# A change to a kernel

A Trainium2 kernel in raw Bass. Each change is traced through the code before it is run; then its result is given, and at the end why.

## The inputs

From the reference program:

~~~python
kernel_name = 'mk_early_fusion_d1_tok_img256_r4_b49295'
~~~

The reference program's inputs, by name, type and shape:

~~~text
x: float32 [8, 64, 56, 56]
txt: float32 [8, 128, 64]
L0_tok_W1: float32 [576, 64]
L0_tok_b1: float32 [64]
L0_tok_W2: float32 [64, 576]
L0_tok_b2: float32 [576]
L0_tok_W3: float32 [576, 64]
L0_tok_b3: float32 [64]
L0_attn_Wq: float32 [64, 64]
L0_attn_Wk: float32 [32, 64]
L0_attn_Wv: float32 [32, 64]
L0_attn_Wo: float32 [64, 64]
L0_ffn_attention_mask: float32 [8, 1, 1, 1024]
L0_ffn_wr: float32 [64, 1]
L0_ffn_br: float32 [1]
L0_ffn_w1: float32 [64, 256]
L0_ffn_b1: float32 [256]
L0_ffn_w2: float32 [256, 64]
L0_ffn_b2: float32 [64]
~~~

## The kernel

This version passes the check below. Parts that the changes do not touch are left out, as marked.

~~~python
from contextlib import ExitStack
import concourse.bass as bass
from concourse import mybir
ALU = mybir.AluOpType
ACT = mybir.ActivationFunctionType
F32 = mybir.dt.float32
BF16 = mybir.dt.bfloat16
U32 = mybir.dt.uint32
AX_X = mybir.AxisListType.X
P = 128
TILE = 512
B, C, H, W = 8, 64, 56, 56
IMG = H * W
TXT = 128
S = IMG + TXT
NH, KV, HD = 8, 4, 8
GROUPS = 2
GH = NH // GROUPS
GKV = KV // GROUPS
KB = -(-S // P)
QB = TILE // P
Q_TILES = [(0, TILE // 2)] + [(t0, min(TILE, S - t0)) for t0 in range(TILE // 2, S, TILE)]
QT = len(Q_TILES)
VW = 32
HEAD_ROWS = 6 * HD
HALF = 64
MAX_PARTS = 2
MASKS = 5
Q_TERM = (0, 0, 0, 1, 1, 2)
K_TERM = (0, 1, 2, 0, 1, 0)
P_RING = 3
S_RING = 3
M_RING = 2
O_RING = 4
AHEAD = 6
STEP_B = 2
PAIRS = B // 2
KS = 3
SHIFTS = KS * KS
UNITS_T = 2 * KS
TEXT_AT = 3
PH, PW = H + 2, W + 2
IMG_ROWS = 8
CT = IMG_ROWS * W
CTILES = H // IMG_ROWS
PARTS = 3
TERMS = len(Q_TERM)
VB = 8
V_PARTS = -(-KB // VB)
EPS = 1e-5
GATE_RING = 4
# ... lines 52 to 57 stand in the diff
TILES = [(t0, min(TILE, S - t0)) for t0 in range(0, S, TILE)]
ALL_TILES = [(q, t0, w) for q in range(PAIRS) for t0, w in TILES]
def tokens(nc, x, txt, conv_w, conv_b, proj_w, tables, h0_out, q_terms, k_terms, v_blocks):
    w1p, w1b, w2p, w2b, w3p, w3b = conv_w
    b1, b2, b3 = conv_b
    wq, wq_turned, wk, wk_turned, wv = proj_w
    centre, mean, cos, sin, identity = tables
    with ExitStack() as ctx:
        def sbuf(name, shape, dt=F32):
            return ctx.enter_context(nc.sbuf_tensor(name, shape, dt))
        def psum(name, shape):
            return ctx.enter_context(nc.psum_tensor(name, shape, F32))
        def sem(name):
            return ctx.enter_context(nc.semaphore(name))
        x_both = sbuf("x_both", [P, PH, PW])
        x_taps = sbuf("x_taps", [P, 2, PH, PW])
        txt_in = sbuf("txt_in", [TXT, P])
        w1p_sb = sbuf("w1p_sb", [P, KS, C])
        w1b_sb = sbuf("w1b_sb", [P, KS, P])
        w2p_sb = sbuf("w2p_sb", [P, KS, P])
        w2b_sb = sbuf("w2b_sb", [P, KS, P])
        w3p_sb = sbuf("w3p_sb", [P, KS, C])
        w3b_sb = sbuf("w3b_sb", [P, KS, P])
        wq_sb = sbuf("wq_sb", [P, 2, P])
        wk_sb = sbuf("wk_sb", [P, 2, C])
        wv_sb = sbuf("wv_sb", [P, C])
        b1_sb = sbuf("b1_sb", [P, 1])
        b2_sb = sbuf("b2_sb", [P, UNITS_T])
        b3_sb = sbuf("b3_sb", [P, 1])
        centre_sb = sbuf("centre_sb", [P, P])
        mean_sb = sbuf("mean_sb", [P, P])
        ident_sb = sbuf("ident_sb", [P, P])
        cos_sb = sbuf("cos_sb", [P, S])
        sin_sb = sbuf("sin_sb", [P, S])
        h1 = sbuf("h1", [P, 2, CT])
        gate = sbuf("gate", [P, GATE_RING, CT])
        gated = sbuf("gated", [P, GATE_RING, CT])
        h0 = sbuf("h0", [P, S])
        square = sbuf("square", [P, CT])
        std = sbuf("std", [P, CT])
        rstd = sbuf("rstd", [P, CT])
        eps_sb = sbuf("eps_sb", [P, 1])
        normed = sbuf("normed", [P, S])
        rot = sbuf("rot", [P, 4, CT])
        full = sbuf("full", [P, 2, CT])
        rest = sbuf("rest", [P, 2, CT])
        q_st = sbuf("q_st", [P, 2, PARTS, CT], BF16)
        k_st = sbuf("k_st", [C, 2, PARTS, CT], BF16)
        v_st = sbuf("v_st", [P, 2, GROUPS, KB, GKV, VW])
        hidden_ps = psum("hidden_ps", [P, TILE])
        gate_ps = psum("gate_ps", [P, 2, TILE])
        token_ps = psum("token_ps", [P, TILE])
        norm_ps = psum("norm_ps", [P, 2, TILE])
        proj_ps = psum("proj_ps", [P, 2, TILE])
        w1_loaded = sem("hidden_weights_loaded")
        w2_loaded = sem("gate_weights_loaded")
        w3_loaded = sem("token_weights_loaded")
        norm_loaded = sem("centre_and_mean_loaded")
        proj_loaded = sem("projection_weights_loaded")
        ident_loaded = sem("identity_loaded")
        tables_loaded = sem("rotary_tables_loaded")
        txt_loaded = sem("text_loaded")
        piece_loaded = [sem(f"rows{n}_loaded") for n in range(CTILES)]
        values_set = sem("value_ones_set")
        hidden_ready = sem("hidden_ready")
        h1_ready = sem("h1_ready")
        gate_ready = sem("gate_ready")
        sigmoid_ready = sem("sigmoid_ready")
        gated_ready = sem("gated_ready")
        gated_used = sem("gated_used")
        token_ready = sem("token_ready")
        h0_ready = sem("h0_ready")
        h0_stored = [sem(f"h0_{n}_stored") for n in range(CTILES + 1)]
        centred = sem("centred")
        squared = sem("squared")
        var_ready = sem("var_ready")
        eps_set = sem("eps_set")
        std_ready = sem("std_ready")
        rstd_ready = sem("rstd_ready")
        normed_ready = sem("normed_ready")
# ... lines 138 to 199 left out
        slot_of = {op: n for n, op in enumerate(slots)}
# ... lines 201 to 216 left out
        def store_parts(sp, m):
            pair, t0, w, _ = POST[m]
            for part, ready in enumerate((high_ready, mid_ready, low_ready)):
# ... lines 220 to 260 left out
        def value_products(pe, n_tile):
            for pair, v in values_at(n_tile):
                n = slot_of[("v", pair, v)]
                pe.wait_ge(proj_used, n - 1)
                for i, kb in enumerate(V_GROUPS[v]):
# ... lines 266 to 269 left out
        def activation_stage(act, m, stage):
# ... lines 271 to 284 left out
            else:
                if m >= 2 and stage == 2:
                    act.wait_ge(parts_stored[m % 2], 16 * 2 * TERMS * (m // 2))
                for i, (rows, st) in enumerate(((P, q_st), (C, k_st))):
# ... lines 289 to 291 left out
        def vector_stage(dve, m, stage):
            _, t0, w, _ = POST[m]
            if stage == 1:
# ... lines 295 to 297 left out
                nc.vector.tensor_tensor(normed[:, t0:t0 + w], norm_ps[:, 0, 0:w], rstd[:, 0:w],
                                        ALU.mult).then_inc(normed_ready, 1)
            else:
# ... lines 301 to 303 left out
                for turned, table in enumerate((cos_sb, sin_sb)):
# ... lines 305 to 308 left out
                    nc.vector.tensor_tensor(rot[0:rows, 2 * (stage - 2) + turned, 0:w],
                                            proj_ps[0:rows, n % 2, 0:w], table[0:rows, t0:t0 + w],
                                            ALU.mult).then_inc(proj_used, 1)
# ... lines 312 to 334 left out
        def sum_and_rest(pool, m):
            _, t0, w, _ = POST[m]
            for i, rows in enumerate((P, C)):
# ... lines 338 to 341 left out
                nc.gpsimd.tensor_tensor(full[0:rows, i, 0:w], rot[0:rows, 2 * i, 0:w],
                                        rot[0:rows, 2 * i + 1, 0:w], ALU.add).then_inc(full_ready, 1)
            for i, (rows, st) in enumerate(((P, q_st), (C, k_st))):
# ... lines 345 to 351 left out
            for i, (rows, st) in enumerate(((P, q_st), (C, k_st))):
# ... lines 353 to 355 left out
        with nc.Block(no_gpsimd_drain=True) as block:
# ... lines 357 to 532 left out
            def _(dve):
                def take_up(idx, t0, w, pair):
# ... lines 535 to 539 left out
                    else:
                        nc.vector.tensor_scalar(h0[:, t0:t0 + w], token_ps[:, 0:w], b3_sb[:], None,
                                                ALU.add).then_inc(h0_ready, 1)
# ... lines 543 to 546 left out
                def gating(n, s):
# ... lines 548 to 556 left out
                    nc.vector.tensor_tensor(gated[:, g % GATE_RING].rearrange("p (h w) -> p h w", h=IMG_ROWS),
                                            gate[:, g % GATE_RING].rearrange("p (h w) -> p h w", h=IMG_ROWS),
                                            taps, ALU.mult).then_inc(gated_ready, 1)
# ... lines 560 to 588 left out
def attention(nc, q_terms, k_terms, v_blocks, masks, heads_out):
    with ExitStack() as ctx:
        def sbuf(name, shape, dt):
            return ctx.enter_context(nc.sbuf_tensor(name, shape, dt))
        def sem(name):
            return ctx.enter_context(nc.semaphore(name))
# ... lines 595 to 606 left out
        scores = ctx.enter_context(nc.psum_tensor("scores", [P, S_RING, TILE], F32))
        max_scores = ctx.enter_context(nc.psum_tensor("max_scores", [P, M_RING, GKV, TILE], F32))
        out_acc = ctx.enter_context(nc.psum_tensor("out_acc", [P, TILE], F32))
# ... lines 610 to 673 left out
        STEPS = [(u, j) for u, (g, t) in enumerate(UNITS) for j in range(-(-(begin[t] + width[t]) // P))]
        DIAGONAL = [k for k, (u, j) in enumerate(STEPS) if j * P >= begin[UNITS[u][1]]]
        first_step = [min(k for k, (v, j) in enumerate(STEPS) if v == u) for u in range(NU)] + [len(STEPS)]
# ... lines 677 to 699 left out
        for u in range(AHEAD, LAST):
            n = len(MAX_OPS[u])
            start = place[u] - place[AHEAD]
            timed += [(start + (complete[u] - start) * (m + 1) / n, op) for m, op in enumerate(MAX_OPS[u])]
# ... lines 704 to 751 left out
        def maximum_reductions(dve, order, base):
            slot_of = {op: n for n, op in enumerate(order)}
            chained = [0]
            def link(ins):
                chained[0] += 1
                ins.then_inc(chain, 1)
                dve.wait_ge(chain, chained[0])
            for n, op in enumerate(order):
# ... lines 760 to 786 left out
                counts = [key_chunks(t, i) for i in range(blocks)]
                for c in sorted(set(counts)):
                    i, k = counts.index(c), counts.count(c)
                    link(nc.vector.tensor_reduce(row_max[:, u % 2, i:i + k],
# ... lines 791 to 793 left out
                link(nc.vector.tensor_copy(high, row_max[:, u % 2, 0:blocks]))
# ... lines 795 to 811 left out
        with nc.Block(no_gpsimd_drain=True) as block:
            @block.tensor
            def _(pe):
                for n, op in enumerate(first_order):
# ... lines 816 to 830 left out
        with nc.Fori(0, B // STEP_B) as step:
            with nc.Block(no_gpsimd_drain=True) as block:
                @block.sync
                def _(sp):
                    def store(u):
                        g, t = UNITS[u]
                        sp.wait_ge(o_copied, u + 1)
                        for s in range(GH):
                            head = g * GH + 2 * (s % GKV) + s // GKV
                            sp.dma_start(heads_out[STEP_B * step + u // BU, head][:, begin[t]:begin[t] + width[t]],
                                         out_sb[VW * s:VW * s + HD + 1, u % O_RING, 0:width[t]]).then_inc(o_stored[u % O_RING], 16)
                    def reload(u):
                        g, t = UNITS[u]
                        sp.wait_ge(s_ready, GH * first_step[u + 1])
                        load_queries(sp, (STEP_B * step + u // BU + 1) & (B - 1), g, t,
                                     unit_loaded[u] if u < len(unit_loaded) else next_loaded)
                    load_keys(sp, STEP_B * step + 1, 1, keys_loaded[1])
                    for _, kind, u in transfers:
# ... lines 849 to 853 left out
                        if (kind, u) == (1, BU - 1):
                            sp.wait_ge(p_used, first_step[BU])
                            load_keys(sp, (STEP_B * step + STEP_B) & (B - 1), 0, keys_loaded[0])
# ... lines 857 to 865 left out
                def _(pool):
                    for k in DIAGONAL:
# ... lines 868 to 870 left out
                        for p in range(2):
                            pool.wait_ge(p_ready, GH * k + GKV * (p + 1))
                            block_probs = probs[0:keys, k % P_RING, GKV * p:GKV * (p + 1), o:o + keys]
                            nc.gpsimd.affine_select(block_probs, block_probs, [[0, GKV], [1, keys]], ALU.is_ge, 0.0,
                                                    base=0, channel_multiplier=-1).then_inc(p_masked, 1)
                @block.scalar
                def _(act):
# ... lines 878 to 883 left out
                    for k, (u, j) in enumerate(STEPS):
# ... lines 885 to 889 left out
                        for s in range(GH):
                            act.wait_ge(s_ready, GH * k + s + 1)
                            nc.scalar.activation(probs[0:keys, k % P_RING, s, o:width[t]],
                                                 scores[0:keys, (GH * k + s) % S_RING, o:width[t]], ACT.Exp,
                                                 scale=float(HD) ** -0.5).then_inc(p_ready, 1)
# ... lines 895 to 970 left out
def inverse_sums(nc, heads_out, inverse):
    with ExitStack() as ctx:
        sums = ctx.enter_context(nc.sbuf_tensor("sums", [P, B, NH * S // P], F32))
        inv = ctx.enter_context(nc.sbuf_tensor("inv", [P, B, NH * S // P], F32))
        loaded = [ctx.enter_context(nc.semaphore(f"sums{b}_loaded")) for b in range(B)]
        done = ctx.enter_context(nc.semaphore("sums_inverted"))
        stored = ctx.enter_context(nc.semaphore("inverses_stored"))
        with nc.Block(no_gpsimd_drain=True) as block:
            @block.sync
            def _(sp):
                per = P // NH
                for b in range(B):
                    sp.dma_start(sums[:, b, :], heads_out[b, :, HD].rearrange("h (c n) -> h c n", c=per)).then_inc(loaded[b], 16)
# ... lines 984 to 988 left out
            def _(dve):
                for b in range(B):
                    dve.wait_ge(loaded[b], 16)
                    nc.vector.reciprocal(inv[:, b], sums[:, b]).then_inc(done, 1)
def second_half(nc, heads_out, inverse, h0_in, wo, wr, br, tables, ff_w, ff_b, y_all, total_all, weights_out):
# ... lines 994 to 996 left out
    with ExitStack() as ctx:
        def sbuf(name, shape, dt=F32):
            return ctx.enter_context(nc.sbuf_tensor(name, shape, dt))
        def psum(name, shape):
            return ctx.enter_context(nc.psum_tensor(name, shape, F32))
        def sem(name):
            return ctx.enter_context(nc.semaphore(name))
# ... lines 1004 to 1032 left out
        loaded = [sem(f"tile_loaded{n}") for n in range(RING)]
# ... lines 1034 to 1052 left out
        def tile_in(m):
            return m % RING, loaded[m % RING], 16 * 3 * (m // RING + 1)
        with nc.Block(no_gpsimd_drain=True) as block:
            @block.sync
            def _(sp):
                def load(m):
# ... lines 1059 to 1064 left out
                    sp.dma_start(heads[:, r, 0:w], two[:, 0:HD, t0:t0 + w]).then_inc(loaded[r], 16)
                    ones = inverse[2 * q:2 * q + 2].rearrange("b h s -> (b h) s")[:, None, t0:t0 + w]
                    sp.dma_start(inv[:, r, 0:w], ones.to_broadcast([2 * NH, HD, w])).then_inc(loaded[r], 16)
                    sp.dma_start(h0[:, r, 0:w], h0_in[q][:, t0:t0 + w]).then_inc(loaded[r], 16)
# ... lines 1069 to 1077 left out
                for m, (q, t0, w) in enumerate(ALL_TILES):
# ... lines 1079 to 1170 left out
                    for e in range(2):
                        act.wait_ge(hidden_ready, 4 * m + 2 * half + e + 1)
                        if m >= 2:
                            act.wait_ge(y_ready, m - 1)
                        nc.scalar.activation(hidden[:, m % 2, half, e, 0:w], hidden_ps[:, e, 0:w], ACT.Gelu_apprx_tanh,
                                             bias=b1_sb[:, half:half + 1]).then_inc(gelu_ready, 1)
                act.wait_ge(const_in, 16 * CONSTS)
                act.wait_ge(eps_set, 1)
                squares(0)
                for m in range(NT + 1):
                    if m < NT:
                        deviation(m)
                    if m >= 1:
                        gelu(m - 1, 0)
                    if m + 1 < NT:
                        squares(m + 1)
                    if m >= 1:
                        gelu(m - 1, 1)
            @block.gpsimd
            def _(pool):
                def multiply(m):
                    w = ALL_TILES[m][2]
                    r, landed, count = tile_in(m)
                    pool.wait_ge(landed, count)
                    if m >= 2:
                        pool.wait_ge(proj_ready, m - 1)
                    nc.gpsimd.tensor_tensor(attn[:, m % 2, 0:w], heads[:, r, 0:w], inv[:, r, 0:w],
                                            ALU.mult).then_inc(attn_ready, 1)
                def add(m):
                    q, t0, w = ALL_TILES[m]
                    pool.wait_ge(normed_ready, m + 1)
                    nc.gpsimd.tensor_tensor(total_all[:, q, t0:t0 + w], normed[:, m % RING, 0:w], h2[:, m % RING, 0:w],
                                            ALU.add).then_inc(total_ready, 1)
                multiply(0)
                multiply(1)
                for m in range(NT):
                    if m + 2 < NT:
                        multiply(m + 2)
                    if m >= 1:
                        add(m - 1)
                add(NT - 1)
            @block.vector
            def _(dve):
                def residual(m):
                    w = ALL_TILES[m][2]
                    dve.wait_ge(proj_ready, m + 1)
                    r, landed, count = tile_in(m)
                    dve.wait_ge(landed, count)
                    if m >= RING:
                        dve.wait_ge(total_ready, m - RING + 1)
                        dve.wait_ge(centred, m - RING + 1)
                    nc.vector.tensor_tensor(h2[:, r, 0:w], proj_ps[:, 0:w], h0[:, r, 0:w], ALU.add).then_inc(h2_ready, 1)
                def take_up(m):
                    q, t0, w = ALL_TILES[m]
                    dve.wait_ge(y_ready, m + 1)
                    nc.vector.tensor_scalar(y_all[:, q, t0:t0 + w], y_ps[:, 0:w], b2_sb[:], None, ALU.add).then_inc(y_set, 1)
                def weigh(m):
                    w = ALL_TILES[m][2]
                    dve.wait_ge(router_ready, m + 1)
                    if m >= RING:
                        dve.wait_ge(router_out[m % RING], 16 * (m // RING))
                    nc.vector.tensor_scalar(router[:, m % RING, 0:w], router_ps[:, 0:w], br_sb[:], None, ALU.add).then_inc(router_set, 1)
                nc.vector.memset(eps_sb[:], EPS).then_inc(eps_set, 1)
                dve.wait_ge(const_in, 16 * CONSTS)
                residual(0)
                residual(1)
                for m in range(NT + 2):
                    if m < NT:
                        w = ALL_TILES[m][2]
                        dve.wait_ge(std_ready, m + 1)
                        nc.vector.reciprocal(rstd[:, m % 2, 0:w], std[:, m % 2, 0:w]).then_inc(rstd_ready, 1)
                        dve.wait_ge(rstd_ready, m + 1)
                        if m >= RING:
                            dve.wait_ge(router_ready, m - RING + 1)
                            dve.wait_ge(total_ready, m - RING + 1)
                        nc.vector.tensor_tensor(normed[:, m % RING, 0:w], centred_ps[:, m % 2, 0:w], rstd[:, m % 2, 0:w],
                                                ALU.mult).then_inc(normed_ready, 1)
                    if m + 2 < NT:
                        residual(m + 2)
                    if m >= 2:
# ... lines 1251 to 1257 stand in the diff
        def sem(name):
            return ctx.enter_context(nc.semaphore(name))
        I32 = mybir.dt.int32
        w = sbuf("weights", [P, SPAN])
        v = sbuf("signed_weights", [P, SPAN])
        ones_block = sbuf("batch_sum_sb", [P, P])
        before_block = sbuf("batch_before_sb", [P, P])
        flags = sbuf("flags", [P, SPAN])
        equal = sbuf("equal", [P, SPAN])
        above = sbuf("above", [P, SPAN])
# ... lines 1268 to 1305 stand in the diff
            def _(dve):
                steps = [0]
                def link(ins):
                    steps[0] += 1
                    ins.then_inc(chain, 1)
# ... lines 1311 to 1336 stand in the diff
                                                    op0=ALU.is_le, op1=ALU.mult))
                link(nc.vector.tensor_tensor(above[:], above[:], flags[:], ALU.add))
                nc.vector.tensor_tensor(chosen[:], w[:], above[:], ALU.mult).then_inc(counted, 1)
def apply_chosen(nc, y_all, total_all, chosen_in, identity, out):
    with ExitStack() as ctx:
        def sbuf(name, shape, dt=F32):
            return ctx.enter_context(nc.sbuf_tensor(name, shape, dt))
        def sem(name):
            return ctx.enter_context(nc.semaphore(name))
        ident_sb = sbuf("ident3_sb", [P, P])
        chosen = sbuf("chosen3", [P, PAIRS, S])
        scaled = sbuf("scaled3", [P, 2, TILE])
        final = sbuf("final3", [P, 2, TILE])
        turned = sbuf("turned3", [P, RING, 2, RUN, C])
        turned_ps = ctx.enter_context(nc.psum_tensor("turned3_ps", [P, 4, RUN, P], F32))
        ident_in = sem("ident3_loaded")
        loaded = [sem(f"chosen{n}_loaded") for n in range(2 * PAIRS)]
        scaled_ready = sem("scaled_ready")
        final_ready = sem("final_ready")
        turned_ready = sem("turned3_ready")
        turned_set = sem("turned3_set")
        stored = [sem(f"out3_{r}_stored") for r in range(RING)]
        NT = len(ALL_TILES)
        def stored_by(m, r):
            return 16 * 2 * len(range(r, m, RING))
        MIDDLE = 4 * TILE
        with nc.Block(no_gpsimd_drain=True) as block:
            @block.sync
            def _(sp):
                for q in range(PAIRS):
                    for part, (a, b) in enumerate(((0, MIDDLE), (MIDDLE, S))):
                        for e in range(2):
                            row = chosen_in[2 * q + e:2 * q + e + 1, a:b]
                            sp.dma_start(chosen[e * C:(e + 1) * C, q, a:b],
                                         row.to_broadcast([C, b - a])).then_inc(loaded[2 * q + part], 16)
                    if q == 0:
                        sp.dma_start(ident_sb[:], identity).then_inc(ident_in, 16)
                for m, (q, t0, w) in enumerate(ALL_TILES):
                    r = m % RING
                    sp.wait_ge(turned_set, m + 1)
                    for e in range(2):
                        sp.dma_start(out[2 * q + e, t0:t0 + w].rearrange("(p k) c -> p (k c)", k=RUN),
                                     turned[0:w // RUN, r, e].rearrange("p k c -> p (k c)")).then_inc(stored[r], 16)
                for r in range(RING):
                    sp.wait_ge(stored[r], stored_by(NT, r))
            @block.vector
            def _(dve):
                for m, (q, t0, w) in enumerate(ALL_TILES):
                    dve.wait_ge(loaded[2 * q + (t0 >= MIDDLE)], 16 * 2)
                    nc.vector.tensor_tensor(scaled[:, m % 2, 0:w], y_all[:, q, t0:t0 + w], chosen[:, q, t0:t0 + w],
                                            ALU.mult).then_inc(scaled_ready, 1)
                    dve.wait_ge(scaled_ready, m + 1)
                    if m >= 2:
                        dve.wait_ge(turned_ready, m - 1)
                    nc.vector.tensor_tensor(final[:, m % 2, 0:w], scaled[:, m % 2, 0:w], total_all[:, q, t0:t0 + w],
                                            ALU.add).then_inc(final_ready, 1)
            @block.tensor
            def _(pe):
                pe.wait_ge(ident_in, 16)
                for m, (q, t0, w) in enumerate(ALL_TILES):
                    pe.wait_ge(final_ready, m + 1)
                    if m >= 4:
                        pe.wait_ge(turned_set, m - 3)
                    for k in range(RUN):
                        last = nc.tensor.transpose(turned_ps[0:w // RUN, m % 4, k], final[:, m % 2, k:w:RUN], ident_sb[:])
                    last.then_inc(turned_ready, 1)
            @block.scalar
            def _(act):
                for m, (q, t0, w) in enumerate(ALL_TILES):
                    r = m % RING
                    act.wait_ge(turned_ready, m + 1)
                    if m >= RING:
                        act.wait_ge(stored[r], stored_by(m, r))
                    rows = w // RUN
                    nc.scalar.copy(turned[0:rows, r].rearrange("p e k c -> p k e c"),
                                   turned_ps[0:rows, m % 4].rearrange("p k (e c) -> p k e c", e=2)).then_inc(turned_set, 1)
def program(nc, a, out):
    def scratch(name, shape, dt=F32):
        return nc.dram_tensor(name, shape, dt, kind="Internal").ap()
    h0 = scratch("h0_dram", (PAIRS, P, S))
    q_terms = scratch("q_terms_dram", (B, NH, HEAD_ROWS, S), BF16)
    k_terms = scratch("k_terms_dram", (B, KV, HEAD_ROWS, S), BF16)
    v_blocks = scratch("v_blocks_dram", (B, GROUPS, P, KB * GKV * VW))
    heads = scratch("heads_dram", (B, NH, HD + 1, S))
    inverse = scratch("inverse_dram", (B, NH, S))
    weights = scratch("weights_dram", (B, S))
    chosen = scratch("chosen_dram", (B, S))
    tokens(nc, a["x"], a["txt"], (a["w1p"], a["w1b"], a["w2p"], a["w2b"], a["w3p"], a["w3b"]),
           (a["b1"], a["b2"], a["b3"]),
           (a["wq"], a["wq_turned"], a["wk"], a["wk_turned"], a["wv"]),
           (a["centre"], a["mean"], a["cos"], a["sin"], a["identity"]), h0, q_terms, k_terms, v_blocks)
    attention(nc, q_terms, k_terms, v_blocks, a["masks"], heads)
    inverse_sums(nc, heads, inverse)
# ... lines 1430 to 1436 stand in the diff
    def two(w):
        k, m = w.shape
        o = np.zeros((2 * k, 2 * m), w.dtype)
        o[:k, :m] = w
        o[k:, m:] = w
        return o
    def taps_in(w):
        return np.ascontiguousarray(np.stack([np.concatenate([w[:, KS * r], w[:, KS * r + 1]], 0) for r in range(KS)], 1).reshape(P, KS * C))
    def taps_out(w):
        rows = np.stack([np.concatenate([w[:, KS * r], w[:, KS * r + 1]], 1) for r in range(KS)], 1).reshape(C, KS * P)
        return np.concatenate([rows, rows], 0)
    def third_tap(w):
        return np.ascontiguousarray(np.stack([two(w[:, KS * r + 2]) for r in range(KS)], 1).reshape(P, KS * P))
    def both_halves(rows):
        return np.concatenate([rows, rows], 0)
    def both(b):
        return np.ascontiguousarray(np.concatenate([b.reshape(C, -1)] * 2, 0))
    turn = np.arange(NH * HD).reshape(NH, 2, HD // 2)[:, ::-1].reshape(NH * HD)
    wq, wk, wv = i["L0_attn_Wq"], i["L0_attn_Wk"], i["L0_attn_Wv"]
    inv_freq = (1.0 / 10000.0 ** (np.arange(0, HD, 2, dtype=np.float32) / np.float32(HD))).astype(np.float32)
    angle = np.outer(np.arange(S, dtype=np.float32), inv_freq).astype(np.float32)
    angle = np.concatenate([angle, angle], -1)
    sign = np.where(np.arange(HD) < HD // 2, -1, 1).astype(np.float32)
    mean = two(np.full((C, C), 1 / C, np.float32))
    w1, w3 = (i[n].reshape(C, SHIFTS, C) for n in ("L0_tok_W1", "L0_tok_W3"))
    w2 = i["L0_tok_W2"].reshape(C, C, SHIFTS).transpose(0, 2, 1)
    b2 = i["L0_tok_b2"].reshape(C, SHIFTS)
    x_rows = np.zeros((B * C, PH * PW + 4), np.float32)
    x_rows[:, :PH * PW] = np.pad(i["x"], ((0, 0), (0, 0), (1, 1), (1, 1))).reshape(B * C, PH * PW)
    x_rows = x_rows.reshape(PAIRS, P, PH * PW + 4)
    at = np.arange(P)
    after = np.where(at[:, None] > at[None, :], -3e38, 0).astype(np.float32)
    same = at[:, None] // ROWS_PER_BATCH == at[None, :] // ROWS_PER_BATCH
    return {
        "x": x_rows,
        "txt": i["txt"].reshape(PAIRS, 2, TXT, C),
        "w1p": taps_in(w1), "w1b": third_tap(w1),
        "w2p": taps_out(w2), "w2b": third_tap(w2),
        "w3p": taps_in(w3), "w3b": third_tap(w3),
        "b1": both(i["L0_tok_b1"]),
        "b2": np.ascontiguousarray(np.concatenate(
            [np.concatenate([b2[:, 0::KS], b2[:, 1::KS]], 0), np.concatenate([b2[:, 2::KS]] * 2, 0)], 1)),
        "b3": both(i["L0_tok_b3"]),
        "wq": two(wq.T),
        "wq_turned": two(wq[turn].T),
        "wk": two(wk.T),
        "wk_turned": two(wk[turn[:KV * HD]].T),
        "wv": two(wv.T),
        "wo": two(i["L0_attn_Wo"].T),
        "wr": two(i["L0_ffn_wr"]),
        "br": np.concatenate([i["L0_ffn_br"].reshape(1, 1)] * 2, 0),
        "ff_w1": np.concatenate([i["L0_ffn_w1"]] * 2, 0),
        "ff_w2": np.ascontiguousarray(i["L0_ffn_w2"].reshape(2, P, C).transpose(1, 0, 2).reshape(P, 2 * C)),
        "ff_b1": np.ascontiguousarray(i["L0_ffn_b1"].reshape(2, P).T),
        "ff_b2": both(i["L0_ffn_b2"]),
        "centre": np.eye(P, dtype=np.float32) - mean,
        "mean": mean,
        "cos": np.ascontiguousarray(np.tile(np.cos(angle).T, (P // HD, 1))),
        "sin": np.ascontiguousarray(np.tile((np.sin(angle) * sign).T, (P // HD, 1))),
        "identity": np.eye(P, dtype=np.float32),
# ... lines 1497 to 1502 stand in the diff
def kernel(**inputs):
    import numpy as np
    import concourse.bacc as bacc
    from concourse.bass_utils import run_bass_kernel_spmd
    nc = bacc.Bacc("TRN2", target_bir_lowering=False, num_devices=1)
    arrays, aps = {}, {}
    for name, array in arranged({k: np.asarray(v) for k, v in inputs.items()}).items():
        arrays["in_" + name] = np.ascontiguousarray(array)
        aps[name] = nc.dram_tensor("in_" + name, array.shape, mybir.dt.from_np(array.dtype), kind="ExternalInput").ap()
    out = nc.dram_tensor("out_0", (B, S, C), F32, kind="ExternalOutput").ap()
    program(nc, aps, out)
    r = run_bass_kernel_spmd(nc, [arrays], core_ids=[0])
    return r.results[0]["out_0"]
~~~

## The check

Each version is built for the chip and then run in the instruction-level simulator with its race detector on. The run must end, and the outputs must be finite and agree with the reference within bounds. A version can fail by a data race, a semaphore race, a deadlock, NaN or inf, wrong values, a read of memory that it has not written, or a refusal by the build. The simulator fills memory that was never written with NaN and refuses most reads of bytes that still belong to an earlier tile.

## Change 1, to the kernel above

~~~diff
--- before.py
+++ after.py
@@ -52,6 +52,9 @@
 TOP = S // 2 - 1
 ROWS_PER_BATCH = P // B
 SPAN = S // ROWS_PER_BATCH
+BITS, DIGIT = 31, 2
+DIGITS = [(max(0, top - DIGIT), min(DIGIT, top)) for top in range(BITS, 0, -DIGIT)]
+WAYS = (1 << DIGIT) - 1
 FF = 4 * C
 RING = 4
 RUN = TILE // P
@@ -1251,7 +1254,7 @@
                         take_up(m - 2)
                     if 1 <= m <= NT:
                         weigh(m - 1)
-def select(nc, weights_in, batch_sum, batch_before, chosen_out):
+def select(nc, weights_in, batch_sum, batch_before, digit_steps, chosen_out):
     with ExitStack() as ctx:
         def sbuf(name, shape, dt=F32):
             return ctx.enter_context(nc.sbuf_tensor(name, shape, dt))
@@ -1268,38 +1271,44 @@
         rank = sbuf("rank", [P, SPAN])
         zeros = sbuf("zeros", [P, SPAN])
         chosen = sbuf("chosen", [P, SPAN])
-        count = sbuf("count", [P, 2])
+        count = sbuf("count", [P, WAYS])
         level = sbuf("level", [P, 1], I32)
-        trial = sbuf("trial", [P, 1], I32)
-        keep = sbuf("keep", [P, 1], I32)
+        steps_sb = sbuf("digit_steps_sb", [P, len(DIGITS), WAYS], I32)
+        trial = sbuf("trial", [P, WAYS], I32)
+        way_flags = sbuf("way_flags", [P, WAYS, SPAN])
+        kept = sbuf("kept", [P, WAYS])
+        digit = sbuf("digit", [P, 1])
+        step = sbuf("digit_step", [P, 1], I32)
         positive = sbuf("positive", [P, 1])
         sign = sbuf("sign", [P, 1])
         wanted = sbuf("wanted", [P, 1])
         threshold = sbuf("threshold", [P, 1])
         room = sbuf("room", [P, 1])
-        count_ps = ctx.enter_context(nc.psum_tensor("count_ps", [P, 2], F32))
+        count_ps = ctx.enter_context(nc.psum_tensor("count_ps", [P, WAYS], F32))
         loaded = sem("weights_in")
         chain = sem("select_steps")
         counted = sem("counted")
         summed = sem("summed")
         stored = sem("chosen_stored")
-        BITS = 31
+        ROUNDS = len(DIGITS)
         with nc.Block(no_gpsimd_drain=True) as block:
             @block.sync
             def _(sp):
                 sp.dma_start(w[:], weights_in.rearrange("b (c n) -> (b c) n", c=ROWS_PER_BATCH)).then_inc(loaded, 16)
                 sp.dma_start(ones_block[:], batch_sum).then_inc(loaded, 16)
                 sp.dma_start(before_block[:], batch_before).then_inc(loaded, 16)
-                sp.wait_ge(counted, BITS + 3)
+                sp.dma_start(steps_sb[:].rearrange("p r k -> p (r k)"), digit_steps).then_inc(loaded, 16)
+                sp.wait_ge(counted, ROUNDS + 3)
                 sp.dma_start(chosen_out.rearrange("b (c n) -> (b c) n", c=ROWS_PER_BATCH), chosen[:]).then_inc(stored, 16)
                 sp.wait_ge(stored, 16)
             @block.tensor
             def _(pe):
-                pe.wait_ge(loaded, 48)
-                for n in range(BITS + 1):
+                pe.wait_ge(loaded, 64)
+                for n in range(ROUNDS + 1):
+                    ways = 1 if n == 0 else (1 << DIGITS[n - 1][1]) - 1
                     pe.wait_ge(counted, n + 1)
-                    nc.tensor.matmul(count_ps[:, 0:1], ones_block[:], count[:, 0:1], start=True, stop=True).then_inc(summed, 1)
-                pe.wait_ge(counted, BITS + 2)
+                    nc.tensor.matmul(count_ps[:, 0:ways], ones_block[:], count[:, 0:ways], start=True, stop=True).then_inc(summed, 1)
+                pe.wait_ge(counted, ROUNDS + 2)
                 nc.tensor.matmul(count_ps[:, 0:1], ones_block[:], count[:, 0:1], start=True, stop=True)
                 nc.tensor.matmul(count_ps[:, 1:2], before_block[:], count[:, 1:2], start=True, stop=True).then_inc(summed, 1)
             @block.vector
@@ -1311,26 +1320,32 @@
                     dve.wait_ge(chain, steps[0])
                 link(nc.vector.memset(level[:], 0))
                 link(nc.vector.memset(zeros[:], 0.0))
-                dve.wait_ge(loaded, 48)
+                dve.wait_ge(loaded, 64)
                 nc.vector.tensor_scalar(flags[:], w[:], 0.0, 0.0, ALU.is_ge, ALU.add, accum_out=count[:, 0:1]).then_inc(counted, 1)
                 dve.wait_ge(summed, 1)
                 link(nc.vector.tensor_scalar(positive[:], count_ps[:, 0:1], float(TOP), None, ALU.is_ge))
                 link(nc.vector.tensor_scalar(sign[:], positive[:], 2.0, -1.0, ALU.mult, ALU.add))
                 link(nc.vector.tensor_scalar(wanted[:], positive[:], float(2 * TOP - S - 1), float(S - TOP + 1), ALU.mult, ALU.add))
                 link(nc.vector.tensor_scalar(v[:], w[:], sign[:], None, ALU.mult))
-                for n in range(BITS):
-                    link(nc.vector.tensor_scalar(trial[:], level[:], 1 << (BITS - 1 - n), None, ALU.bitwise_or))
-                    nc.vector.tensor_scalar(flags[:], v[:], trial[:].bitcast(F32), 0.0, ALU.is_ge, ALU.add,
-                                            accum_out=count[:, 0:1]).then_inc(counted, 1)
+                for n, (shift, bits) in enumerate(DIGITS):
+                    ways = (1 << bits) - 1
+                    link(nc.vector.tensor_tensor(trial[:, 0:ways], steps_sb[:, n, 0:ways], level[:].to_broadcast([P, ways]),
+                                                 ALU.bitwise_or))
+                    for k in range(ways):
+                        counts = nc.vector.tensor_scalar(way_flags[:, k], v[:], trial[:, k:k + 1].bitcast(F32), 0.0, ALU.is_ge, ALU.add,
+                                                         accum_out=count[:, k:k + 1])
+                    counts.then_inc(counted, 1)
                     dve.wait_ge(summed, n + 2)
-                    link(nc.vector.tensor_scalar(keep[:], count_ps[:, 0:1], wanted[:], None, ALU.is_ge))
-                    link(nc.vector.copy_predicated(level[:], keep[:], trial[:]))
+                    link(nc.vector.tensor_scalar(kept[:, 0:ways], count_ps[:, 0:ways], wanted[:], 0.0, ALU.is_ge, ALU.add,
+                                                 accum_out=digit[:]))
+                    link(nc.vector.tensor_scalar(step[:], digit[:], float(1 << shift), None, ALU.mult))
+                    link(nc.vector.tensor_tensor(level[:], level[:], step[:], ALU.bitwise_or))
                 link(nc.vector.tensor_scalar(threshold[:], level[:].bitcast(F32), sign[:], None, ALU.mult))
                 link(nc.vector.tensor_scalar(equal[:], w[:], threshold[:], None, ALU.is_equal))
                 link(nc.vector.tensor_scalar(above[:], w[:], threshold[:], 0.0, ALU.is_gt, ALU.add, accum_out=count[:, 0:1]))
                 link(nc.vector.tensor_tensor_scan(rank[:], equal[:], zeros[:], 0.0, ALU.add, ALU.add))
                 nc.vector.tensor_copy(count[:, 1:2], rank[:, SPAN - 1:SPAN]).then_inc(counted, 1)
-                dve.wait_ge(summed, BITS + 2)
+                dve.wait_ge(summed, ROUNDS + 2)
                 link(nc.vector.tensor_scalar(room[:], count_ps[:, 0:1], -1.0, float(TOP), ALU.mult, ALU.add))
                 link(nc.vector.tensor_tensor(room[:], room[:], count_ps[:, 1:2], ALU.subtract))
                 link(nc.vector.scalar_tensor_tensor(out=flags[:], in0=rank[:], scalar=room[:], in1=equal[:],
@@ -1430,7 +1445,7 @@
     with nc.sbuf_tensor("y_all", [P, PAIRS, S], F32) as y_all, nc.sbuf_tensor("total_all", [P, PAIRS, S], F32) as total_all:
         second_half(nc, heads, inverse, h0, a["wo"], a["wr"], a["br"], (a["centre"], a["mean"]),
                     (a["ff_w1"], a["ff_w2"]), (a["ff_b1"], a["ff_b2"]), y_all, total_all, weights)
-        select(nc, weights, a["batch_sum"], a["batch_before"], chosen)
+        select(nc, weights, a["batch_sum"], a["batch_before"], a["digit_steps"], chosen)
         apply_chosen(nc, y_all, total_all, chosen, a["identity"], out)
 def arranged(i):
     import numpy as np
@@ -1497,6 +1512,8 @@
         "masks": np.stack([np.eye(P, dtype=np.float32), both_halves(np.eye(P, dtype=np.float32)[:HALF]),
                            both_halves(after.T[:HALF]), both_halves(np.eye(P, dtype=np.float32)[HALF:]),
                            both_halves(after.T[HALF:])]),
+        "digit_steps": np.tile(np.array([[(k + 1) << shift if k + 1 < 1 << bits else 0 for k in range(WAYS)] for shift, bits in DIGITS],
+                                        np.int32).reshape(1, -1), (P, 1)),
         "batch_sum": same.astype(np.float32),
         "batch_before": (same & (at[:, None] < at[None, :])).astype(np.float32),
     }
~~~

### Trace

1. The hunks, in order.
 - Constants: `BITS, DIGIT = 31, 2`, `DIGITS` and `WAYS` become module names.
 - `select` gains the parameter `digit_steps`.
 - Buffers: `count`, `trial` and `count_ps` widen to `WAYS`. `keep` goes. `steps_sb`, `way_flags`, `kept`, `digit` and `step` are new.
 - Sync: a fourth load on `loaded`, and the store waits `ROUNDS + 3`.
 - Tensor: waits `loaded` 64, runs `ROUNDS + 1` matmuls of width `ways`, then the two tail matmuls.
 - Vector: 16 rounds of several trials each, with a digit sum in place of `copy_predicated`.
 - `program` passes `a["digit_steps"]`, and `arranged` builds that array.

2. Constants. `range(31, 0, -2)` gives 31, 29, ..., 3, 1, which is 16 values. The pairs are (29,2), (27,2), ..., (1,2), (0,1). They cover bits 30 to 0 once each. `WAYS` is 3 and `ROUNDS` is 16. The last round has `ways` = 1.

3. The table. `(k + 1) << shift if k + 1 < 1 << bits else 0` parses as a conditional with test `k + 1 < (1 << bits)`. Row 0 is 1<<29, 2<<29, 3<<29; the largest is 1610612736, below 2^31, so `np.int32` holds it. Row 15 is 1, 0, 0. The shape is 16 by 3, flattened to (1, 48) and tiled to (128, 48). The destination `steps_sb[:].rearrange("p r k -> p (r k)")` is [128, 48] of I32, and the source is int32, so the DMA on sync casts nothing. The order r then k matches `steps_sb[:, n, 0:ways]`.

4. `loaded`. Four DMAs add 16 each to one semaphore. Could a wait be met by a mixture of partial completions? The Trainium skill's DMA page warns of that for waits below the total. Both consumers wait for 64, the full sum, so all four have landed: `pe.wait_ge(loaded, 64)` and `dve.wait_ge(loaded, 64)`. Closed.

5. `counted`. The sign count makes 1. Round n makes n + 2, so round 15 makes 17. The `tensor_copy` of `rank` makes 18 and the final product 19. The tensor engine waits n + 1 for n = 0..16, that is 1..17, then `ROUNDS + 2` = 18. Sync waits 19. Every value is produced exactly once.

6. `summed`. The loop gives 17 increments and the tail gives the 18th. The vector engine waits 1, then n + 2 (2 in round 0, 9 in round 7, 17 in round 15), then 18. No wait precedes its own cause: matmul n needs `counted` n + 1, raised before the vector wait on `summed` n + 1. No cycle.

7. Widths on the two sides. Matmul 0 takes `count[:, 0:1]`, written by the sign count. Matmul n takes `(1 << DIGITS[n - 1][1]) - 1` columns: 3 for n = 1..15 and 1 for n = 16. Vector round n - 1 writes the same columns. Is any unwritten column of `count` or `count_ps` read? `kept` reads `count_ps[:, 0:ways]` with the same `ways`, so no. In the tail, columns 0 and 1 of `count` are rewritten by `above` and `tensor_copy`. The 3-column output lies inside one bank. Each matmul has `start=True`, so it overwrites, and no partial sum is left to be spoiled.

8. One increment for three counts. Only the last instruction does `counts.then_inc(counted, 1)`. Can the matmul read `count[:, 0:1]` or `count[:, 1:2]` before the first two have written? The skill's PSUM page calls the vector queue strict FIFO, and the vector page says the next operation does not start until the pipe has emptied. The vector page's stale-read warning concerns a later vector instruction that reads a predecessor's result with no wait. Here the three instructions read only `v` and `trial`, both behind `link` waits, and write separate `way_flags[:, k]` and separate `count` columns. No counting instruction reads or rewrites another's output. The increment rides on the third instruction, accumulator output included, whose completion follows the first two in that pipeline. The page does not state completion order for accumulator reads in so many words, so a small doubt remains over how the race detector sees it.

9. Reuse across rounds. `trial` is rewritten in round n + 1 after `summed` n + 2, which follows the third count of round n. `count` is rewritten after the same wait, so the matmul has read it. `count_ps` is rewritten by matmul n + 2 after `counted` n + 3, which comes after the linked read into `kept`. `way_flags` has the same ordering. Bank collision: the tensor write and vector read alternate through these semaphores, so none.

10. Vector chain within a round. `trial` needs `level`, linked by the previous round or by the memset. `kept` and `digit` are linked, then `step` is linked, then `level` is linked. Each reads a value whose producer was waited for through `chain`. `link` counts in `steps[0]`; the new names `step` and `steps_sb` do not rebind `steps`.

11. Legality. `tensor_tensor(trial, steps_sb, level.to_broadcast, bitwise_or)` has all I32 operands in SBUF starting at partition 0; the skill's operand page says raw-bit mode is exact on the 32-bit lane. `level[:]` is [P, 1], so it broadcasts to [P, 3] with a zero step. The counting scalar is `trial[:, k:k + 1].bitcast(F32)`, [P, 1] of equal element size, at a 4-byte-aligned address. `kept` has one PSUM tensor input and one SBUF pointer scalar, F32. All accumulators are F32.

12. Numbers. Is the digit right? Trials rise with k, and non-negative float patterns order as integers, so the counts fall with k. The number of `count >= wanted` is therefore the largest accepted digit, from 0 to 3. In round 0, if only k = 0 passes, `digit` = 1 and `step` = 2^29. The largest `step` is 3·2^29, two significant bits, exact in fp32 and within int32; the float-to-I32 conversion loses nothing. ORing touches bits still zero in `level`. Could multiplication of the integer lose bits past 2^24? Only a small digit times a power of two is formed, so it stays exact. Within the rounds, the full 31-bit `level` passes only through `bitwise_or`.

13. Could a trial be NaN or infinity? That needs exponent bits all ones, hence `0x60000000` accepted in round 0, about 3.7e19. `wanted` is `TOP` or `S - TOP + 1`, both far above zero, so ordinary router weights refuse it. If no elements pass, `digit` is 0 and `level` is unchanged. After 16 rounds `level` equals the earlier bitwise search's result.

14. Leftovers. `keep` is read nowhere in the printed code. `BITS` no longer needs a local. SBUF growth is about 2.7 KiB in a small stage: `way_flags` takes 3·204·4 = 2448 bytes per partition.

15. Weighing. The riskiest access is the tensor engine's read of `count[:, 0:ways]` under an increment held only by the last of three counts. It closes on `counts.then_inc(counted, 1)` with in-order vector execution and distinct output columns. The wait totals, table, digit arithmetic and widths agree on every trip. The forecast is a pass, with the residual doubt at step 8.

Verdict before the run: it passes the check (chance of passing: 87 in 100).

### Result

The version passed the check. It also gave the right result on a Trainium2 chip.

## Why change 1 passed

A near version failed with a data race:

~~~text
RaceCondition: Single-core race (core 0)
WRITE(flags) without proper synchronization with prior op WRITE(flags) which is DVE instruction #4402, but this WRITE is only synchronized with DVE instructions through #4401.
Prior Instruction I-26764 : DVE TensorScalarPtr wait:S[select_steps]>=7 out=[dt.float32@flags_set:[[204, 128], [1, 204]], dt.float32@count_set:[[7, 128], [1, 1]]] in=[dt.float32@signed_weights_set:[[204, 128], [1, 204]], dt.float32@trial_set:[[7, 128], [1, 1]], 0] op0=AluOpType.is_ge reverse0=False op1=AluOpType.add reverse1=False apply_transpose=False is_tensor_scalar_addr=False is_scalar_tensor_tensor=False is_tensor_tensor_scan=False negate_second_output=False 
[cut]
~~~

From that version to this one:

~~~diff
--- before.py
+++ after.py
@@ -53,5 +53,5 @@
 ROWS_PER_BATCH = P // B
 SPAN = S // ROWS_PER_BATCH
-BITS, DIGIT = 31, 3
+BITS, DIGIT = 31, 2
 DIGITS = [(max(0, top - DIGIT), min(DIGIT, top)) for top in range(BITS, 0, -DIGIT)]
 WAYS = (1 << DIGIT) - 1
@@ -1276,4 +1276,5 @@
         steps_sb = sbuf("digit_steps_sb", [P, len(DIGITS), WAYS], I32)
         trial = sbuf("trial", [P, WAYS], I32)
+        way_flags = sbuf("way_flags", [P, WAYS, SPAN])
         kept = sbuf("kept", [P, WAYS])
         digit = sbuf("digit", [P, 1])
@@ -1332,5 +1333,5 @@
                                                  ALU.bitwise_or))
                     for k in range(ways):
-                        counts = nc.vector.tensor_scalar(flags[:], v[:], trial[:, k:k + 1].bitcast(F32), 0.0, ALU.is_ge, ALU.add,
+                        counts = nc.vector.tensor_scalar(way_flags[:, k], v[:], trial[:, k:k + 1].bitcast(F32), 0.0, ALU.is_ge, ALU.add,
                                                          accum_out=count[:, k:k + 1])
                     counts.then_inc(counted, 1)
~~~

The fragile place is the run of up to three counts in a round. They issue on the vector engine with no wait between them, and only the last one increments `counted`. Each also writes its full elementwise output. The change sends these to separate slices, `way_flags[:, k]`, and the sums to separate `count[:, k:k + 1]`, so no two write the same bytes.

The near version wrote `flags[:]` in every trip. Its message names WRITE(flags) against the prior WRITE(flags), with the later write synchronized only through DVE instruction #4401, not #4402. The prior instruction waits for `select_steps` 7: two memsets, four setup links, one `trial` link. It is therefore the first count of round 0; the second is likely the later writer, as its text is cut. The rule comes from the message: issue order on the vector engine does not order two writes of one buffer.

The replaced code also wrote `flags[:]` each round, but once, with `dve.wait_ge(summed, n + 2)` before the next. That wait still guards reuse of `way_flags` between rounds. `DIGIT` also differs, but two trips suffice for the race. Three-bit digits with separate outputs: not run.

The trace in hindsight. Step 8 decided it: "separate `way_flags[:, k]` and separate `count` columns". Step 15 ranked the matmul's read of `count` as riskiest; the near run shows the output overwrite was the one caught. False in step 8: "the next operation does not start until the pipe has emptied". The vector page adds that a next op that is not held starts earlier, and these counts all start in one quadrant. On step 14: the declared bytes add to 2668 per partition, about 2.6 KiB. False in step 1: "16 rounds of several trials each"; the last round has one, as step 2 says. Step 13 assumes "ordinary router weights". The simulator pass settles that its race detector accepts one increment for the counts; the chip run gave the right result separately.

To carry over. When one vector instruction per round becomes several with no wait between them, check every output they write, including an elementwise result nobody reads beside the accumulator: each needs its own bytes, or a wait or an explicit drain.
